# A change to a kernel

A Trainium2 kernel in raw Bass. Each change is traced through the code before it is run; then its result is given, and at the end why.

## The inputs

From the reference program:

~~~python
kernel_name = 'mk_audio_tower_d1_tok_audfeat512_r4_936d05'
~~~

The reference program's inputs, by name, type and shape:

~~~text
x: float32 [64, 32, 250]
L0_tok_W_ve: float32 [128, 32]
L0_tok_b_ve: float32 [128]
L0_tok_W_lin: float32 [128, 128]
L0_tok_b_lin: float32 [128]
L0_attn_w_qkv: float32 [384, 128]
L0_attn_w_out: float32 [128, 128]
L0_attn_b_out: float32 [128]
L0_ffn_attn_w: float32 [128, 1]
L0_ffn_attn_b: float32 [1]
L0_ffn_gate_w: float32 [128, 8]
L0_ffn_gate_b: float32 [8]
L0_ffn_w1: float32 [8, 128, 512]
L0_ffn_b1: float32 [8, 512]
L0_ffn_w2: float32 [8, 512, 128]
L0_ffn_b2: float32 [8, 128]
~~~

## The kernel

This version passes the check below. Parts that the changes do not touch are left out, as marked.

~~~python
import math
from contextlib import ExitStack
import numpy as np
import concourse.bass as bass
from concourse import mybir
F32 = mybir.dt.float32
BF16 = mybir.dt.bfloat16
U32 = mybir.dt.uint32
ALU = mybir.AluOpType
ACT = mybir.ActivationFunctionType
AX_X = mybir.AxisListType.X
B, C, T = 64, 32, 250
D = 128
NH, HD = 8, 16
E, HID, TOPK = 8, 512, 2
P = 125
NT = T // P
U = 4
G = B // U
HC = HID // D
VW = HD + 1
RING = 4
ALPHA = 0.1
LAMBDA = -math.log(0.9)
Q_SCALE = 1.0 / (math.sqrt(HD) * LAMBDA)
EPS = 1e-5
ROWS_DOT, ROWS_MAX = 3 * HD, 96
ROW_K, ROW_1, ROW_M = ROWS_MAX, ROWS_MAX + 1, ROWS_MAX + 2
ROWS_ALL = ROWS_MAX + 4
HG = 4
CG = D // HG
# ... lines 32 to 48 left out
        self.first, self.u = first, u
    def plus(self, k):
        carry, u = divmod(self.u + k, U)
        return Row(self.first + U * carry if carry else self.first, u)
# ... lines 53 to 55 left out
    def count(self, each=1, upto=None):
        upto = each if upto is None else upto
        return self.first * each + (self.u * each + upto)
# ... lines 59 to 64 left out
    def after(self, k):
        return not self.static or self.first + self.u - k >= 0
def run_pipeline(eng, iteration):
    for i in range(-4, U):
        iteration(Row(0, 0).plus(i))
    with eng.Fori(U, B - 2 * U, U) as first:
        for u in range(U):
            iteration(Row(first, u))
    for i in range(B - 2 * U, B + 2):
        iteration(Row(0, 0).plus(i))
def dma_count(row, each):
    return 16 * each * (row.first // U + 1) if row.static else row.first * (16 * each // U) + 16 * each
def smooths_next(row):
    return row.exists and row.u == U - 1 and (not row.static or row.first + U < B)
def attention_phase(nc, h_all, xt_all, sg_all, consts, x, W_ve, W_lin_T, b_ve, b_lin, w_qkv_T,
                    w_out_T, b_out, attn_w, gate_w):
    with ExitStack() as ctx:
        def sb(name, shape, dt=F32):
            return ctx.enter_context(nc.sbuf_tensor(name, shape, dt))
        def sem(name):
            return ctx.enter_context(nc.semaphore(name))
        def bank(name):
            return ctx.enter_context(nc.psum_tensor(name, [D, 512], F32))
        ps_s = [bank(f"ps_s{i}") for i in range(2)]
        ps_st = [bank(f"ps_st{i}") for i in range(2)]
        ps_in = bank("ps_in")
        ps_qk = bank("ps_qk")
        ps_o = bank("ps_o")
        ps_tail = bank("ps_tail")
        ps_max = ps_tail[:, 0:P].bitcast(BF16)[:, 0:P]
        identf = sb("identf", [D, D])
        identb = sb("identb", [D, D], BF16)
        diag = sb("diag", [D, NT, P], BF16)
        stacks = sb("stacks", [D, RING, 2, NH, T], BF16)
# ... lines 99 to 102 left out
        keep = sb("keep", [D, 1])
# ... lines 104 to 107 left out
        w_att = sb("w_att", [D, 4, D])
# ... lines 109 to 113 left out
        h_in = sb("h_in", [D, NT, D])
        st1, st2 = sb("st1", [D, NT, 6]), sb("st2", [D, NT, 6])
        mv1, mv2 = sb("mv1", [D, NT, 2]), sb("mv2", [D, NT, 2])
        ve1, ve2 = sb("ve1", [D, 2, NT]), sb("ve2", [D, 2, NT])
        rs1, rs2 = sb("rs1", [D, 2, NT]), sb("rs2", [D, 2, NT])
        xn1, xn2 = sb("xn1", [D, NT, D]), sb("xn2", [D, NT, D])
        x1t = sb("x1t", [D, T])
        parts = sb("parts", [D, 4, T], BF16)
# ... lines 122 to 126 left out
        o_sb = sb("o_sb", [D, 2, T])
        o_rec = sb("o_rec", [D, NT, NH])
        o_n = sb("o_n", [D, NT, NH, HD])
        ot = o_sb[:, 0, :]
        spare = xt_all[:, B - 8:B, :, :].rearrange("p b a t -> p (b a t)").bitcast(F32)
        const = spare[:, 0:D + NT * P + 2 * T]
        at0 = D + NT * P + 2 * T
# ... lines 134 to 136 left out
        w_q_raw = spare[:, at0 + 3 * D:at0 + 4 * D]
        w_ve_wide = spare[:, at0 + 4 * D:at0 + 5 * D]
        b_ve_col = spare[:, at0 + 5 * D:at0 + 5 * D + 1]
        scratch = [nc.dram_tensor(f"scratch{i}", (6, D, T), BF16, kind="Internal").ap() for i in range(2)]
        s_parts = [sem(f"parts_in_dram{i}") for i in range(RING)]
        s_const, s_w, s_x = sem("consts_loaded"), sem("weights_loaded"), sem("x_loaded")
        s_stack = [sem(f"stack_in_place{i}") for i in range(RING)]
        s_mrow = [sem(f"max_rows_in_place{i}") for i in range(RING)]
        s_prep, s_pv, s_pw = sem("prepared_vector"), sem("prepared_pool"), sem("embedding_product")
# ... lines 146 to 153 left out
        (s_s, s_max, s_mh, s_ml, s_mt, s_mr, s_st, s_exp, s_pvp) = (sem(n) for n in (
            "scores", "score_max", "max_hi", "max_lo", "max_turned", "max_rows", "scores_t",
            "exp_done", "pv_product"))
# ... lines 157 to 169 left out
        def _(sp):
# ... lines 171 to 180 left out
            sp.dma_start(w_att[:, 1:3, :], w_qkv_T[:, D:3 * D].rearrange("p (a d) -> p a d", a=2)).then_inc(s_w, 16)
            sp.dma_start(w_att[:, 3, :], w_out_T).then_inc(s_w, 16)
            sp.dma_start(wrf[:, 0:1], attn_w).then_inc(s_w, 16)
            sp.dma_start(wrf[:, 1:1 + E], gate_w).then_inc(s_w, 16)
            sp.wait_ge(s_keep, 2 + 2 * RING)
            def max_rows(row):
                sp.wait_ge(s_mr, row.count())
                sp.dma_start(stacks[ROW_M:ROW_M + 2, row.u, 0, :, :].rearrange("r h (t p) -> r (h t) p", t=NT),
                             mxt[:]).then_inc(s_mrow[row.u], 16)
            def stack(row):
                sp.wait_ge(s_qkh, row.count())
                sp.wait_ge(s_qkl, row.count())
                place = scratch[row.u % 2]
                for first in range(3):
                    sp.dma_start(place[2 * first:2 * first + 2].rearrange("g p t -> p g t"),
                                 parts[:, first:first + 2, :]).then_inc(s_parts[row.u], 16)
                sp.wait_ge(s_parts[row.u], dma_count(row, 3))
                for which in range(2):
                    src = place[3 * which:3 * which + 3]
                    sp.dma_start(stacks[0:ROWS_DOT, row.u, which, :, :],
                                 src.rearrange("g (d h) t -> g d (h t)", d=HD)).then_inc(s_stack[row.u], 16)
            def iteration(i):
                emb, new, nxt = i.plus(4), i.plus(3), i.plus(1)
                if nxt.exists:
                    max_rows(nxt)
                if new.exists:
                    stack(new)
                if smooths_next(emb):
                    sp.wait_ge(s_diff, emb.first // U + 1)
                    sp.dma_start(x_raw[:], x_group(emb.first // U + 1)).then_inc(s_x, 16)
            run_pipeline(sp, iteration)
        @block.gpsimd
        def _(pool):
            pool.memset(power[:], -0.5).then_inc(s_pv, 1)
            pool.memset(v_sb[:], 1.0).then_inc(s_pv, 1)
            pool.wait_ge(s_pv, 2)
            pool.wait_ge(s_w, 16 * 10)
            pool.wait_ge(s_pw, 2)
            def embed_out(row):
                pool.wait_ge(s_hraw, row.count())
                if row.after(1):
                    pool.wait_ge(s_xn1, row.plus(-1).count(NT))
                    pool.wait_ge(s_hres, row.plus(-1).count())
                pool.tensor_tensor(h_in[0:P, :, :], h_raw[0:P, :, :], wide(bias_in[0:P, :]), ALU.add).then_inc(s_hin, 1)
            def keep_residual(row):
                pool.wait_ge(s_hin, row.count())
                pool.tensor_tensor(h_all[0:P, row.index, :].rearrange("p (t d) -> p t d", t=NT), h_in[0:P, :, :],
                                   wide(b_out_row[0:P, :]), ALU.add).then_inc(s_hres, 1)
            def deviation(row, ve, rs, s_var, s_pow, s_rs):
                pool.wait_ge(s_var, row.count(2))
                pool.tensor_tensor(rs[0:P, 0, :], ve[0:P, 0, :], power[0:P, :], ALU.pow).then_inc(s_pow, 1)
                pool.wait_ge(s_pow, row.count())
                pool.tensor_tensor(rs[0:P, 1, :], ve[0:P, 1, :], rs[0:P, 0, :], ALU.mult).then_inc(s_rs, 1)
            def iteration(i):
                emb, old = i.plus(4), i.plus(-1)
                if emb.exists:
                    embed_out(emb)
                    deviation(emb, ve1, rs1, s_ve1, s_rp1, s_rs1)
                if old.exists:
                    deviation(old, ve2, rs2, s_ve2, s_rp2, s_rs2)
                if emb.exists:
                    keep_residual(emb)
            run_pipeline(pool, iteration)
        @block.scalar
        def _(act):
            act.wait_ge(s_pv, 2)
            def embed_out(row):
                act.wait_ge(s_emb, row.count())
                if row.after(1):
                    act.wait_ge(s_hin, row.plus(-1).count())
                act.copy(h_raw[0:P, :, :].rearrange("p t d -> p (t d)"), ps_in[0:P, 0:NT * D]).then_inc(s_hraw, 1)
            def normed(row, src, rs, xn, s_rs, s_turned, s_done):
                act.wait_ge(s_rs, row.count())
                if row.after(1):
                    act.wait_ge(s_turned, row.plus(-1).count())
                for t in range(NT):
                    act.activation(xn[0:P, t, :], src(t), ACT.Identity, bias=rs[0:P, 1, t:t + 1],
                                   scale=rs[0:P, 0, t:t + 1]).then_inc(s_done, 1)
            def norm1_out(row):
                act.wait_ge(s_x1t, row.count())
                if row.after(1):
                    act.wait_ge(s_v, row.plus(-1).count())
                act.copy(x1t[:], ps_in[:, 0:T]).then_inc(s_x1e, 1)
            def qk_hi(row):
                act.wait_ge(s_qk, row.count())
                if row.after(1):
                    act.wait_ge(s_parts[(row.u - 1) % RING], dma_count(row.plus(-1), 3))
                act.copy(parts[:, 1:3, :], ps_qk[:, 0:2 * T].rearrange("p (a t) -> p a t", a=2)).then_inc(s_qkh, 1)
            def v_out(row):
                act.wait_ge(s_v, row.count())
                act.copy(v_sb[0:P, row.u, :, :, 0:HD],
                         ps_in[0:P, 0:NT * D].rearrange("p (t h d) -> p t h d", t=NT, h=NH)).then_inc(s_vsb, 1)
            def exps(row, h):
                act.wait_ge(s_st, row.count(NH, h + 1))
                if h % HG == 0 and row.after(1):
                    act.wait_ge(s_pvp, row.plus(-1).count(2, h // HG + 1))
                act.activation(pt[0:P, h, :, :].rearrange("p a t -> p (a t)"),
                               ps_st[h % 2][0:P, 0:NT * T], ACT.Exp, scale=LAMBDA).then_inc(s_exp, 1)
            def max_out(row):
                act.wait_ge(s_mt, row.count())
                if row.after(1):
                    act.wait_ge(s_mrow[(row.u - 1) % RING], dma_count(row.plus(-1), 1))
                act.copy(mxt[:], ps_max[0:2 * NH * NT, :]).then_inc(s_mr, 1)
            def o_out(row):
                act.wait_ge(s_pvp, row.count(2))
                if row.after(1):
                    act.wait_ge(s_prj, row.plus(-1).count())
                act.copy(o_sb[:].rearrange("p g t -> p (g t)"), ps_o[:, 0:2 * T]).then_inc(s_oev, 1)
            def o_turned_out(row):
                act.wait_ge(s_ot, row.count())
                act.copy(ot, ps_tail[:, 0:T]).then_inc(s_otb, 1)
            def norm2_hi(row):
                act.wait_ge(s_x2t, row.count())
                act.copy(xt_all[:, row.index, 0, :], ps_tail[:, 0:T]).then_inc(s_x2h, 1)
            def iteration(i):
                emb, new, nxt, old, done = i.plus(4), i.plus(3), i.plus(1), i.plus(-1), i.plus(-2)
                for h in range(NH):
                    if i.exists:
                        exps(i, h)
                    if h == 0 and nxt.exists:
                        max_out(nxt)
                    if h == 0 and new.exists:
                        norm1_out(new)
                    if h == 1 and old.exists:
                        o_out(old)
                    if h == 1 and done.exists:
                        norm2_hi(done)
                    if h == 2 and new.exists:
                        qk_hi(new)
                    if h == 3 and new.exists:
                        v_out(new)
                    if h == 4 and emb.exists:
                        embed_out(emb)
                    if h == 5 and old.exists:
                        o_turned_out(old)
                    if h == 6 and emb.exists:
                        normed(emb, lambda t: h_in[0:P, t, :], rs1, xn1, s_rs1, s_x1t, s_xn1)
                    if h == 7 and old.exists:
                        normed(old, lambda t: h_all[0:P, old.index, t * D:(t + 1) * D], rs2, xn2, s_rs2, s_x2t, s_xn2)
            run_pipeline(act, iteration)
        @block.vector
        def _(dve):
            dve.memset(keep[:], 1.0 - ALPHA).then_inc(s_prep, 1)
            dve.memset(x_diff[:, 0:1], 0.0).then_inc(s_prep, 1)
            dve.memset(w_emb[:], 0.0).then_inc(s_prep, 1)
            dve.memset(ps_o[:], 0.0).then_inc(s_prep, 1)
            dve.wait_ge(s_const, 32)
            dve.tensor_copy(identb[:], identf[:]).then_inc(s_keep, 1)
            dve.tensor_copy(diag[:].rearrange("p a t -> p (a t)"), const[:, D:D + NT * P]).then_inc(s_keep, 1)
            for which in range(2):
                at = D + NT * P + which * T
                for r in range(RING):
                    dve.tensor_copy(stacks[:, r, which, :, :], wide(const[:, at:at + T], NH)).then_inc(s_keep, 1)
            dve.wait_ge(s_w, 16 * 10)
            dve.tensor_scalar(w_att[:, 0, :], w_q_raw, Q_SCALE, None, ALU.mult).then_inc(s_wv, 1)
# ... lines 336 to 339 left out
            dve.wait_ge(s_pw, 1)
            dve.wait_ge(s_prep, 4)
            dve.tensor_tensor(bias_in[:], ps_in[:, D:2 * D], b_lin_row, ALU.add).then_inc(s_pw, 1)
            for q in range(U):
                r = slice(q * C, (q + 1) * C)
                dve.tensor_scalar(w_emb[r, q, :], ps_in[r, 0:D], ALPHA / 2, None, ALU.mult).then_inc(s_pw, 1)
            def smooth(group, last_row):
                dve.wait_ge(s_x, group * 16 + 16)
                dve.tensor_tensor(x_diff[:, 1:T], x_raw[:, 1:T], x_raw[:, 0:T - 1], ALU.subtract).then_inc(s_diff, 1)
                dve.wait_ge(s_diff, group + 1)
                dve.tensor_scalar(starts[:], x_diff[:, 0:T:T - 1], 1.0 / ALPHA, None, ALU.mult).then_inc(s_ends, 1)
                dve.wait_ge(s_ends, group * 3 + 1)
                kept = keep[:].broadcast_to([D, T - 1])
                dve.tensor_tensor_scan(x_left[:, 1:T], kept, x_diff[:, 1:T], starts[:, 0:1],
                                       ALU.mult, ALU.add).then_inc(s_scan, 1)
                dve.tensor_copy(x_left[:, 0:1], starts[:, 0:1]).then_inc(s_ends, 1)
                dve.wait_ge(s_scan, group * 2 + 1)
                dve.tensor_tensor_scan(x_diff[:, T - 2::-1], kept, x_diff[:, T - 2::-1], starts[:, 1:2],
                                       ALU.mult, ALU.add).then_inc(s_scan, 1)
                dve.tensor_copy(x_diff[:, T - 1:T], starts[:, 1:2]).then_inc(s_ends, 1)
                dve.wait_ge(s_scan, group * 2 + 2)
                dve.wait_ge(s_ends, group * 3 + 3)
                if last_row is not None:
                    dve.wait_ge(s_emb, last_row.count())
                dve.tensor_tensor(x_sum[:], x_left[:], x_diff[:], ALU.add).then_inc(s_smooth, 1)
                dve.wait_ge(s_smooth, group * 2 + 1)
                dve.memset(x_diff[:, 0:1], 0.0).then_inc(s_smooth, 1)
            def score_max(row, h):
                dve.wait_ge(s_s, row.count(NH, h + 1))
                if h == 0 and row.after(1):
                    dve.wait_ge(s_ml, row.plus(-1).count())
                dve.tensor_reduce(mx[0:P, h * NT:(h + 1) * NT],
                                  ps_s[h % 2][0:P, 0:NT * T].rearrange("p (a t) -> p a t", a=NT),
                                  AX_X, ALU.max).then_inc(s_max, 1)
# ... lines 374 to 380 left out
            def stats(row, src, st, s_stat):
                for t in range(NT):
                    dve.bn_stats(st[0:P, t, :], src(t)).then_inc(s_stat, 1)
            def aggregate(row, st, mv, ve, s_agg, s_var):
                for t in range(NT):
                    dve.bn_aggr(mv[0:P, t, :], st[0:P, t, :]).then_inc(s_agg, 1)
                dve.wait_ge(s_agg, row.count(NT))
                dve.tensor_scalar(ve[0:P, 0, :], mv[0:P, :, 1], EPS, None, ALU.add).then_inc(s_var, 1)
                dve.tensor_scalar(ve[0:P, 1, :], mv[0:P, :, 0], -1.0, None, ALU.mult).then_inc(s_var, 1)
            def low(row, dst, psum, hi, s_hi, s_lo):
                dve.wait_ge(s_hi, row.count())
                dve.tensor_tensor(dst, psum, hi, ALU.subtract).then_inc(s_lo, 1)
# ... lines 393 to 399 left out
            def residual(row):
                dve.wait_ge(s_prj, row.count())
                dve.wait_ge(s_hres, row.count())
                h = h_all[0:P, row.index, :]
                dve.tensor_tensor(h, ps_tail[0:P, 0:NT * D], h, ALU.add).then_inc(s_h2, 1)
            def router_out(row):
                dve.wait_ge(s_sg, row.count())
                dve.tensor_copy(sg_all[0:P, row.index, :, :].rearrange("p t e -> p (t e)"),
                                ps_tail[0:P, 0:NT * (1 + E)]).then_inc(s_sgo, 1)
            smooth(0, None)
            def iteration(i):
                emb, new, mid, old, done = i.plus(4), i.plus(3), i.plus(2), i.plus(-1), i.plus(-2)
                for h in range(NH):
                    if h == 4 and old.exists:
                        o_normed(old)
                    if h == 5 and emb.exists:
                        dve.wait_ge(s_hin, emb.count())
                        stats(emb, lambda t: h_in[0:P, t, :], st1, s_st1)
                        dve.wait_ge(s_st1, emb.count(NT))
                    if h == 7 and old.exists:
                        dve.wait_ge(s_h2, old.count())
                    if mid.exists:
                        score_max(mid, h)
                    if h == 2 and done.exists:
                        low(done, xt_all[:, done.index, 1, :], ps_tail[:, 0:T], xt_all[:, done.index, 0, :],
                            s_x2h, s_x2l)
                    if h == 2 and new.exists:
                        low(new, parts[:, 0:4:3, :], ps_qk[:, 0:2 * T].rearrange("p (a t) -> p a t", a=2),
                            parts[:, 1:3, :], s_qkh, s_qkl)
                    if h == 3 and done.exists:
                        router_out(done)
                    if h == 5 and emb.exists:
                        aggregate(emb, st1, mv1, ve1, s_ag1, s_ve1)
                    if h == 6 and old.exists:
                        residual(old)
                    if h == 7 and old.exists:
                        stats(old, lambda t: h_all[0:P, old.index, t * D:(t + 1) * D], st2, s_st2)
                        dve.wait_ge(s_st2, old.count(NT))
                    if h == 7 and mid.exists:
                        max_parts(mid)
                    if h == 7 and old.exists:
                        aggregate(old, st2, mv2, ve2, s_ag2, s_ve2)
                    if h == 7 and smooths_next(emb):
                        smooth(emb.first // U + 1, emb)
            run_pipeline(dve, iteration)
        @block.tensor
        def _(pe):
            pe.wait_ge(s_w, 16 * 10)
            pe.matmul(ps_in[:, 0:D], w_ve_wide, w_linT, start=True, stop=True)
            pe.wait_ge(s_wv, 4)
            pe.matmul(ps_in[:, D:2 * D], b_ve_wide, w_linT, start=True, stop=True).then_inc(s_pw, 1)
            pe.wait_ge(s_pw, 2 + U)
            pe.wait_ge(s_keep, 2 + 2 * RING)
            def embed(row):
                if row.u == 0:
                    pe.wait_ge(s_smooth, row.first // U * 2 + 1)
                if row.after(1):
                    pe.wait_ge(s_vsb, row.plus(-1).count())
                for t in range(NT):
                    last = pe.matmul(ps_in[0:P, t * D:(t + 1) * D], x_sum[:, t * P:(t + 1) * P],
                                     w_emb[:, row.u, :], start=True, stop=True)
                last.then_inc(s_emb, 1)
            def turn(dst, src):
                for t in range(NT):
                    last = pe.transpose(dst[:, t * P:(t + 1) * P], src(t), identf[0:P, 0:P])
                return last
            def turn_norm1(row):
                pe.wait_ge(s_xn1, row.count(NT))
                turn(ps_in, lambda t: xn1[0:P, t, :]).then_inc(s_x1t, 1)
            def qk(row):
                pe.wait_ge(s_x1e, row.count())
                if row.after(1):
                    pe.wait_ge(s_qkl, row.plus(-1).count())
                for a in range(2):
                    last = pe.matmul(ps_qk[:, a * T:(a + 1) * T], w_att[:, a, :], x1t[:], start=True, stop=True)
                last.then_inc(s_qk, 1)
            def values(row):
                for t in range(NT):
                    last = pe.matmul(ps_in[0:P, t * D:(t + 1) * D], x1t[:, t * P:(t + 1) * P], w_att[:, 2, :],
                                     start=True, stop=True)
                last.then_inc(s_v, 1)
            def scores(row, h):
                if h == 0:
                    pe.wait_ge(s_stack[row.u], dma_count(row, 2))
                if h >= 2 or row.after(1):
                    pe.wait_ge(s_max, row.count(NH, h - 1))
                for t in range(NT):
                    last = pe.matmul(ps_s[h % 2][0:P, t * T:(t + 1) * T], head(0, row, h, ROWS_MAX, t * P, P),
                                     head(1, row, h, ROWS_MAX, 0, T), start=True, stop=True)
                last.then_inc(s_s, 1)
            def turn_max(row):
                pe.wait_ge(s_ml, row.count())
                if row.after(3):
                    pe.wait_ge(s_h2, row.plus(-3).count())
                pe.transpose(ps_max[0:2 * NH * NT, :], mxp[0:P, :, :].rearrange("p a h -> p (a h)"),
                             identb[0:P, 0:P]).then_inc(s_mt, 1)
            def scores_t(row, h):
                if h == 0:
                    pe.wait_ge(s_mrow[row.u], dma_count(row, 1))
                if h >= 2 or row.after(1):
                    pe.wait_ge(s_exp, row.count(NH, h - 1))
                for t in range(NT):
                    dst = ps_st[h % 2][0:P, t * T:(t + 1) * T]
                    pe.matmul(dst, head(1, row, h, ROWS_ALL, t * P, P), head(0, row, h, ROWS_ALL, 0, T),
                              start=True, stop=True)
                    last = pe.matmul(dst[:, t * P:(t + 1) * P], identb[0:P, 0:P], diag[0:P, t, :],
                                     start=False, stop=True, skip_group_check=True)
                last.then_inc(s_st, 1)
            def weigh(row, g):
                pe.wait_ge(s_exp, row.count(NH, HG * (g + 1)))
                if g == 0:
                    pe.wait_ge(s_vsb, row.count())
                    if row.after(1):
                        pe.wait_ge(s_oev, row.plus(-1).count())
                for k in range(NT):
                    for j in range(HG):
                        last = pe.matmul(ps_o[CG * j:CG * j + VW, g * T:(g + 1) * T],
                                         v_sb[0:P, row.u, k, HG * g + j, :], pt[0:P, HG * g + j, k, :],
                                         start=(k == 0), stop=(k == NT - 1))
                last.then_inc(s_pvp, 1)
            def turn_to_tokens(row):
                if row.after(1):
                    pe.wait_ge(s_sgo, row.plus(-1).count())
                pe.wait_ge(s_oev, row.count())
                for t in range(NT):
                    for g in range(2):
                        last = pe.transpose(ps_tail[0:P, (2 * t + g) * D:(2 * t + g + 1) * D],
                                            o_sb[:, g, t * P:(t + 1) * P], identf[:])
                last.then_inc(s_oq, 1)
            def turn_o(row):
                pe.wait_ge(s_on, row.count())
                turn(ps_tail, lambda t: o_n[0:P, t, :, :].rearrange("p h d -> p (h d)")).then_inc(s_ot, 1)
            def project(row):
                pe.wait_ge(s_otb, row.count())
                for t in range(NT):
                    last = pe.matmul(ps_tail[0:P, t * D:(t + 1) * D], ot[:, t * P:(t + 1) * P], w_att[:, 3, :],
                                     start=True, stop=True)
                last.then_inc(s_prj, 1)
            def turn_norm2(row):
                if row.plus(3).exists:
                    pe.wait_ge(s_mr, row.plus(3).count())
                pe.wait_ge(s_xn2, row.count(NT))
                turn(ps_tail, lambda t: xn2[0:P, t, :]).then_inc(s_x2t, 1)
            def router(row):
                pe.wait_ge(s_x2l, row.count())
                for t in range(NT):
                    dst = ps_tail[0:P, t * (1 + E):(t + 1) * (1 + E)]
                    for n, (part, w) in enumerate(((0, wrh), (0, wrl), (1, wrh))):
                        last = pe.matmul(dst, xt_all[:, row.index, part, t * P:(t + 1) * P], w[:],
                                         start=(n == 0), stop=(n == 2))
                last.then_inc(s_sg, 1)
            def iteration(i):
                emb, new, mid, nxt, old, done = (i.plus(k) for k in (4, 3, 2, 1, -1, -2))
                for h in range(NH):
                    if i.exists:
                        scores_t(i, h)
                    if mid.exists:
                        scores(mid, h)
                    if h == 0 and nxt.exists:
                        turn_max(nxt)
                    if h == 0 and new.exists:
                        turn_norm1(new)
                    if h == 1 and old.exists:
                        weigh(old, 1)
                    if h == 1 and done.exists:
                        turn_norm2(done)
                    if h == 1 and new.exists:
                        qk(new)
                    if h == 2 and new.exists:
                        values(new)
                    if h == 3 and done.exists:
                        router(done)
                    if h == 3 and old.exists:
                        turn_to_tokens(old)
                    if h == 3 and emb.exists:
                        embed(emb)
                    if h == 4 and old.exists:
                        turn_o(old)
                    if h == 5 and i.exists:
                        weigh(i, 0)
                    if h == 6 and old.exists:
                        project(old)
            run_pipeline(pe, iteration)
def experts_phase(nc, h_all, xt_all, sg_all, consts, attn_b, gate_b, w1, b1, w2, b2, out):
    with ExitStack() as ctx:
        def sb(name, shape, dt=F32):
            return ctx.enter_context(nc.sbuf_tensor(name, shape, dt))
        def sem(name):
            return ctx.enter_context(nc.semaphore(name))
        def bank(name):
            return ctx.enter_context(nc.psum_tensor(name, [D, 512], F32))
# ... lines 591 to 642 left out
        def _(sp):
            sp.dma_start(const[:], consts[:, 0:D]).then_inc(s_c, 16)
            sp.dma_start(attn_b_col[:], attn_b.partition_broadcast(B)).then_inc(s_c, 16)
            sp.dma_start(gate_b_row[:], gate_b.partition_broadcast(B)).then_inc(s_c, 16)
            sp.dma_start(b1f[:], b1).then_inc(s_c, 16)
            sp.dma_start(b2f[:], b2).then_inc(s_c, 16)
            for e in range(E):
                if e >= 2:
                    sp.wait_ge(s_cast, 2 * (e - 1))
                sp.dma_start(w1f[:, e % 2, :], w1[e]).then_inc(s_w[e % 2], 16)
                sp.dma_start(w2f[:, e % 2, :, :], w2[e].rearrange("(c p) o -> p c o", p=D)).then_inc(s_w[e % 2], 16)
            sp.wait_ge(s_rv, 16)
            sp.dma_start(chosen[:], top_i[:, 0:TOPK]).then_inc(s_idx, 16)
            with sp.Fori(0, B, 1) as b:
                sp.wait_ge(s_o, b + 1)
                sp.dma_start(out[b].rearrange("(t p) d -> p t d", p=P),
                             out_sb[0:P, :].rearrange("p (t d) -> p t d", t=NT)).then_inc(s_w_out, 16)
            sp.wait_ge(s_w_out, 16 * B)
        @block.gpsimd
        def _(pool):
            pool.memset(ones[:], 1.0).then_inc(s_cast_ones, 1)
            for e in range(E):
                pool.memset(iota[:, e:e + 1], float(e))
            pool.memset(small[:, 8:9], 0.0).then_inc(s_cast_ones, 1)
# ... lines 667 to 844 left out
    def row(b, first=False, last=False):
# ... lines 846 to 853 left out
    row(0, first=True)
# ... lines 855 to 859 left out
def bass_audio_tower(nc, consts, x, W_ve, W_lin_T, b_ve, b_lin, w_qkv_T, w_out_T, b_out,
                     attn_w, attn_b, gate_w, gate_b, w1, b1, w2, b2, out):
    with ExitStack() as ctx:
        h_all = ctx.enter_context(nc.sbuf_tensor("h_all", [D, B, NT * D], F32))
        xt_all = ctx.enter_context(nc.sbuf_tensor("xt_all", [D, B, 2, T], BF16))
        sg_all = ctx.enter_context(nc.sbuf_tensor("sg_all", [D, B, NT, 1 + E], F32))
# ... lines 866 to 868 left out
_INS = ["x", "W_ve", "W_lin_T", "b_ve", "b_lin", "w_qkv_T", "w_out_T", "b_out", "attn_w", "attn_b",
        "gate_w", "gate_b", "w1", "b1", "w2", "b2"]
def kernel(x, L0_tok_W_ve, L0_tok_b_ve, L0_tok_W_lin, L0_tok_b_lin, L0_attn_w_qkv, L0_attn_w_out,
# ... lines 872 to 876 left out
    qk = qkv[:2 * D].reshape(2, NH, HD, D).transpose(0, 2, 1, 3).reshape(2 * D, D)
# ... lines 878 to 887 left out
    for name, a in laid_out.items():
        a = np.ascontiguousarray(a)
        arrays[f"in_{name}"] = a
        args.append(nc.dram_tensor(f"in_{name}", a.shape, mybir.dt.from_np(a.dtype), kind="ExternalInput").ap())
    args.append(nc.dram_tensor("out_h", (B, T, D), F32, kind="ExternalOutput").ap())
# ... lines 893 to 896 left out
~~~

## The check

Each version is built for the chip and then run in the instruction-level simulator with its race detector on. The run must end, and the outputs must be finite and agree with the reference within bounds. A version can fail by a data race, a semaphore race, a deadlock, NaN or inf, wrong values, a read of memory that it has not written, or a refusal by the build. The simulator fills memory that was never written with NaN and refuses most reads of bytes that still belong to an earlier tile.

## Change 1, to the kernel above

~~~diff
--- before.py
+++ after.py
@@ -88,10 +88,12 @@
         ps_s = [bank(f"ps_s{i}") for i in range(2)]
         ps_st = [bank(f"ps_st{i}") for i in range(2)]
         ps_in = bank("ps_in")
+        ps_x1 = ps_in[:, 2 * D:4 * D]
+        ps_max = ps_x1[:, 0:P].bitcast(BF16)[:, 0:P]
         ps_qk = bank("ps_qk")
         ps_o = bank("ps_o")
+        ps_x2 = ps_o[:, 2 * D:4 * D]
         ps_tail = bank("ps_tail")
-        ps_max = ps_tail[:, 0:P].bitcast(BF16)[:, 0:P]
         identf = sb("identf", [D, D])
         identb = sb("identb", [D, D], BF16)
         diag = sb("diag", [D, NT, P], BF16)
@@ -127,7 +129,7 @@
         o_sb = sb("o_sb", [D, 2, T])
         o_rec = sb("o_rec", [D, NT, NH])
         o_n = sb("o_n", [D, NT, NH, HD])
-        ot = o_sb[:, 0, :]
+        ot = sb("ot", [D, T])
         spare = xt_all[:, B - 8:B, :, :].rearrange("p b a t -> p (b a t)").bitcast(F32)
         const = spare[:, 0:D + NT * P + 2 * T]
         at0 = D + NT * P + 2 * T
@@ -137,7 +139,7 @@
         w_q_raw = spare[:, at0 + 3 * D:at0 + 4 * D]
         w_ve_wide = spare[:, at0 + 4 * D:at0 + 5 * D]
         b_ve_col = spare[:, at0 + 5 * D:at0 + 5 * D + 1]
-        scratch = [nc.dram_tensor(f"scratch{i}", (6, D, T), BF16, kind="Internal").ap() for i in range(2)]
+        scratch = [nc.dram_tensor(f"scratch{i}", (4, D, T), BF16, kind="Internal").ap() for i in range(2)]
         s_parts = [sem(f"parts_in_dram{i}") for i in range(RING)]
         s_const, s_w, s_x = sem("consts_loaded"), sem("weights_loaded"), sem("x_loaded")
         s_stack = [sem(f"stack_in_place{i}") for i in range(RING)]
@@ -187,20 +189,20 @@
                 sp.wait_ge(s_mr, row.count())
                 sp.dma_start(stacks[ROW_M:ROW_M + 2, row.u, 0, :, :].rearrange("r h (t p) -> r (h t) p", t=NT),
                              mxt[:]).then_inc(s_mrow[row.u], 16)
-            def stack(row):
+            def parts_out(row):
                 sp.wait_ge(s_qkh, row.count())
                 sp.wait_ge(s_qkl, row.count())
-                place = scratch[row.u % 2]
-                for first in range(3):
-                    sp.dma_start(place[2 * first:2 * first + 2].rearrange("g p t -> p g t"),
-                                 parts[:, first:first + 2, :]).then_inc(s_parts[row.u], 16)
-                sp.wait_ge(s_parts[row.u], dma_count(row, 3))
-                for which in range(2):
-                    src = place[3 * which:3 * which + 3]
-                    sp.dma_start(stacks[0:ROWS_DOT, row.u, which, :, :],
-                                 src.rearrange("g (d h) t -> g d (h t)", d=HD)).then_inc(s_stack[row.u], 16)
+                sp.dma_start(scratch[row.u % 2].rearrange("g p t -> p g t"), parts[:]).then_inc(s_parts[row.u], 16)
+            def stack(row):
+                sp.wait_ge(s_parts[row.u], dma_count(row, 1))
+                for which, to, first, n in ((0, 0, 0, 2), (1, 0, 2, 1), (0, 2, 1, 1), (1, 1, 2, 2)):
+                    sp.dma_start(stacks[to * HD:(to + n) * HD, row.u, which, :, :],
+                                 scratch[row.u % 2][first:first + n].rearrange("g (d h) t -> g d (h t)", d=HD)
+                                 ).then_inc(s_stack[row.u], 16)
             def iteration(i):
                 emb, new, nxt = i.plus(4), i.plus(3), i.plus(1)
+                if new.exists:
+                    parts_out(new)
                 if nxt.exists:
                     max_rows(nxt)
                 if new.exists:
@@ -232,13 +234,13 @@
                 pool.wait_ge(s_pow, row.count())
                 pool.tensor_tensor(rs[0:P, 1, :], ve[0:P, 1, :], rs[0:P, 0, :], ALU.mult).then_inc(s_rs, 1)
             def iteration(i):
-                emb, old = i.plus(4), i.plus(-1)
+                emb, done = i.plus(4), i.plus(-2)
                 if emb.exists:
                     embed_out(emb)
+                if done.exists:
+                    deviation(done, ve2, rs2, s_ve2, s_rp2, s_rs2)
+                if emb.exists:
                     deviation(emb, ve1, rs1, s_ve1, s_rp1, s_rs1)
-                if old.exists:
-                    deviation(old, ve2, rs2, s_ve2, s_rp2, s_rs2)
-                if emb.exists:
                     keep_residual(emb)
             run_pipeline(pool, iteration)
         @block.scalar
@@ -260,11 +262,11 @@
                 act.wait_ge(s_x1t, row.count())
                 if row.after(1):
                     act.wait_ge(s_v, row.plus(-1).count())
-                act.copy(x1t[:], ps_in[:, 0:T]).then_inc(s_x1e, 1)
+                act.copy(x1t[:], ps_x1[:, 0:T]).then_inc(s_x1e, 1)
             def qk_hi(row):
                 act.wait_ge(s_qk, row.count())
                 if row.after(1):
-                    act.wait_ge(s_parts[(row.u - 1) % RING], dma_count(row.plus(-1), 3))
+                    act.wait_ge(s_parts[(row.u - 1) % RING], dma_count(row.plus(-1), 1))
                 act.copy(parts[:, 1:3, :], ps_qk[:, 0:2 * T].rearrange("p (a t) -> p a t", a=2)).then_inc(s_qkh, 1)
             def v_out(row):
                 act.wait_ge(s_v, row.count())
@@ -281,49 +283,53 @@
                 if row.after(1):
                     act.wait_ge(s_mrow[(row.u - 1) % RING], dma_count(row.plus(-1), 1))
                 act.copy(mxt[:], ps_max[0:2 * NH * NT, :]).then_inc(s_mr, 1)
-            def o_out(row):
-                act.wait_ge(s_pvp, row.count(2))
-                if row.after(1):
-                    act.wait_ge(s_prj, row.plus(-1).count())
-                act.copy(o_sb[:].rearrange("p g t -> p (g t)"), ps_o[:, 0:2 * T]).then_inc(s_oev, 1)
+            def o_out(row, g):
+                act.wait_ge(s_pvp, row.count(2, g + 1))
+                if row.after(1):
+                    act.wait_ge(s_oq, row.plus(-1).count())
+                act.copy(o_sb[:, g, :], ps_o[:, 0:T]).then_inc(s_oev, 1)
             def o_turned_out(row):
                 act.wait_ge(s_ot, row.count())
-                act.copy(ot, ps_tail[:, 0:T]).then_inc(s_otb, 1)
+                if row.after(1):
+                    act.wait_ge(s_prj, row.plus(-1).count())
+                act.copy(ot[:], ps_tail[:, 0:T]).then_inc(s_otb, 1)
             def norm2_hi(row):
                 act.wait_ge(s_x2t, row.count())
-                act.copy(xt_all[:, row.index, 0, :], ps_tail[:, 0:T]).then_inc(s_x2h, 1)
+                act.copy(xt_all[:, row.index, 0, :], ps_x2[:, 0:T]).then_inc(s_x2h, 1)
             def iteration(i):
                 emb, new, nxt, old, done = i.plus(4), i.plus(3), i.plus(1), i.plus(-1), i.plus(-2)
                 for h in range(NH):
                     if i.exists:
                         exps(i, h)
-                    if h == 0 and nxt.exists:
+                    if h == 0 and new.exists:
+                        qk_hi(new)
+                    if h == 0 and emb.exists:
+                        embed_out(emb)
+                    if h == 2 and old.exists:
+                        o_out(old, 1)
+                    if h == 2 and nxt.exists:
                         max_out(nxt)
-                    if h == 0 and new.exists:
-                        norm1_out(new)
-                    if h == 1 and old.exists:
-                        o_out(old)
-                    if h == 1 and done.exists:
-                        norm2_hi(done)
-                    if h == 2 and new.exists:
-                        qk_hi(new)
                     if h == 3 and new.exists:
                         v_out(new)
+                    if h == 3 and done.exists:
+                        normed(done, lambda t: h_all[0:P, done.index, t * D:(t + 1) * D], rs2, xn2, s_rs2, s_x2t, s_xn2)
                     if h == 4 and emb.exists:
-                        embed_out(emb)
+                        normed(emb, lambda t: h_in[0:P, t, :], rs1, xn1, s_rs1, s_x1t, s_xn1)
+                    if h == 5 and i.exists:
+                        o_out(i, 0)
+                    if h == 5 and done.exists:
+                        norm2_hi(done)
                     if h == 5 and old.exists:
                         o_turned_out(old)
                     if h == 6 and emb.exists:
-                        normed(emb, lambda t: h_in[0:P, t, :], rs1, xn1, s_rs1, s_x1t, s_xn1)
-                    if h == 7 and old.exists:
-                        normed(old, lambda t: h_all[0:P, old.index, t * D:(t + 1) * D], rs2, xn2, s_rs2, s_x2t, s_xn2)
+                        norm1_out(emb)
             run_pipeline(act, iteration)
         @block.vector
         def _(dve):
             dve.memset(keep[:], 1.0 - ALPHA).then_inc(s_prep, 1)
             dve.memset(x_diff[:, 0:1], 0.0).then_inc(s_prep, 1)
             dve.memset(w_emb[:], 0.0).then_inc(s_prep, 1)
-            dve.memset(ps_o[:], 0.0).then_inc(s_prep, 1)
+            dve.memset(ps_o[:, 0:T], 0.0).then_inc(s_prep, 1)
             dve.wait_ge(s_const, 32)
             dve.tensor_copy(identb[:], identf[:]).then_inc(s_keep, 1)
             dve.tensor_copy(diag[:].rearrange("p a t -> p (a t)"), const[:, D:D + NT * P]).then_inc(s_keep, 1)
@@ -343,20 +349,23 @@
             for q in range(U):
                 r = slice(q * C, (q + 1) * C)
                 dve.tensor_scalar(w_emb[r, q, :], ps_in[r, 0:D], ALPHA / 2, None, ALU.mult).then_inc(s_pw, 1)
-            def smooth(group, last_row):
+            kept = keep[:].broadcast_to([D, T - 1])
+            def differences(group):
                 dve.wait_ge(s_x, group * 16 + 16)
                 dve.tensor_tensor(x_diff[:, 1:T], x_raw[:, 1:T], x_raw[:, 0:T - 1], ALU.subtract).then_inc(s_diff, 1)
                 dve.wait_ge(s_diff, group + 1)
                 dve.tensor_scalar(starts[:], x_diff[:, 0:T:T - 1], 1.0 / ALPHA, None, ALU.mult).then_inc(s_ends, 1)
+            def average_forward(group):
                 dve.wait_ge(s_ends, group * 3 + 1)
-                kept = keep[:].broadcast_to([D, T - 1])
                 dve.tensor_tensor_scan(x_left[:, 1:T], kept, x_diff[:, 1:T], starts[:, 0:1],
                                        ALU.mult, ALU.add).then_inc(s_scan, 1)
                 dve.tensor_copy(x_left[:, 0:1], starts[:, 0:1]).then_inc(s_ends, 1)
+            def average_backward(group):
                 dve.wait_ge(s_scan, group * 2 + 1)
                 dve.tensor_tensor_scan(x_diff[:, T - 2::-1], kept, x_diff[:, T - 2::-1], starts[:, 1:2],
                                        ALU.mult, ALU.add).then_inc(s_scan, 1)
                 dve.tensor_copy(x_diff[:, T - 1:T], starts[:, 1:2]).then_inc(s_ends, 1)
+            def both_averages(group, last_row):
                 dve.wait_ge(s_scan, group * 2 + 2)
                 dve.wait_ge(s_ends, group * 3 + 3)
                 if last_row is not None:
@@ -405,42 +414,55 @@
             def router_out(row):
                 dve.wait_ge(s_sg, row.count())
                 dve.tensor_copy(sg_all[0:P, row.index, :, :].rearrange("p t e -> p (t e)"),
-                                ps_tail[0:P, 0:NT * (1 + E)]).then_inc(s_sgo, 1)
-            smooth(0, None)
+                                ps_x2[0:P, 0:NT * (1 + E)]).then_inc(s_sgo, 1)
+            differences(0)
+            average_forward(0)
+            average_backward(0)
+            both_averages(0, None)
             def iteration(i):
                 emb, new, mid, old, done = i.plus(4), i.plus(3), i.plus(2), i.plus(-1), i.plus(-2)
                 for h in range(NH):
+                    if h == 0 and done.exists:
+                        dve.wait_ge(s_h2, done.count())
+                    if h == 1 and done.exists:
+                        dve.wait_ge(s_st2, done.count(NT))
+                    if h == 3 and emb.exists:
+                        dve.wait_ge(s_st1, emb.count(NT))
+                    if mid.exists:
+                        score_max(mid, h)
+                    if h == 0 and done.exists:
+                        stats(done, lambda t: h_all[0:P, done.index, t * D:(t + 1) * D], st2, s_st2)
+                    if h == 1 and done.exists:
+                        aggregate(done, st2, mv2, ve2, s_ag2, s_ve2)
+                    if h == 1 and new.exists:
+                        low(new, parts[:, 0:4:3, :], ps_qk[:, 0:2 * T].rearrange("p (a t) -> p a t", a=2),
+                            parts[:, 1:3, :], s_qkh, s_qkl)
+                    if h == 2 and emb.exists:
+                        dve.wait_ge(s_hin, emb.count())
+                        stats(emb, lambda t: h_in[0:P, t, :], st1, s_st1)
+                    if h == 3 and emb.exists:
+                        aggregate(emb, st1, mv1, ve1, s_ag1, s_ve1)
                     if h == 4 and old.exists:
                         o_normed(old)
-                    if h == 5 and emb.exists:
-                        dve.wait_ge(s_hin, emb.count())
-                        stats(emb, lambda t: h_in[0:P, t, :], st1, s_st1)
-                        dve.wait_ge(s_st1, emb.count(NT))
+                    if h == 5 and done.exists:
+                        low(done, xt_all[:, done.index, 1, :], ps_x2[:, 0:T], xt_all[:, done.index, 0, :],
+                            s_x2h, s_x2l)
                     if h == 7 and old.exists:
-                        dve.wait_ge(s_h2, old.count())
-                    if mid.exists:
-                        score_max(mid, h)
-                    if h == 2 and done.exists:
-                        low(done, xt_all[:, done.index, 1, :], ps_tail[:, 0:T], xt_all[:, done.index, 0, :],
-                            s_x2h, s_x2l)
-                    if h == 2 and new.exists:
-                        low(new, parts[:, 0:4:3, :], ps_qk[:, 0:2 * T].rearrange("p (a t) -> p a t", a=2),
-                            parts[:, 1:3, :], s_qkh, s_qkl)
-                    if h == 3 and done.exists:
+                        residual(old)
+                    if h == 7 and done.exists:
                         router_out(done)
-                    if h == 5 and emb.exists:
-                        aggregate(emb, st1, mv1, ve1, s_ag1, s_ve1)
-                    if h == 6 and old.exists:
-                        residual(old)
-                    if h == 7 and old.exists:
-                        stats(old, lambda t: h_all[0:P, old.index, t * D:(t + 1) * D], st2, s_st2)
-                        dve.wait_ge(s_st2, old.count(NT))
                     if h == 7 and mid.exists:
                         max_parts(mid)
-                    if h == 7 and old.exists:
-                        aggregate(old, st2, mv2, ve2, s_ag2, s_ve2)
-                    if h == 7 and smooths_next(emb):
-                        smooth(emb.first // U + 1, emb)
+                    if smooths_next(emb):
+                        group = emb.first // U + 1
+                        if h == 2:
+                            differences(group)
+                        if h == 3:
+                            average_forward(group)
+                        if h == 5:
+                            average_backward(group)
+                        if h == 6:
+                            both_averages(group, emb)
             run_pipeline(dve, iteration)
         @block.tensor
         def _(pe):
@@ -453,8 +475,8 @@
             def embed(row):
                 if row.u == 0:
                     pe.wait_ge(s_smooth, row.first // U * 2 + 1)
-                if row.after(1):
-                    pe.wait_ge(s_vsb, row.plus(-1).count())
+                if row.after(2):
+                    pe.wait_ge(s_vsb, row.plus(-2).count())
                 for t in range(NT):
                     last = pe.matmul(ps_in[0:P, t * D:(t + 1) * D], x_sum[:, t * P:(t + 1) * P],
                                      w_emb[:, row.u, :], start=True, stop=True)
@@ -464,8 +486,10 @@
                     last = pe.transpose(dst[:, t * P:(t + 1) * P], src(t), identf[0:P, 0:P])
                 return last
             def turn_norm1(row):
+                if row.after(3):
+                    pe.wait_ge(s_mr, row.plus(-3).count())
                 pe.wait_ge(s_xn1, row.count(NT))
-                turn(ps_in, lambda t: xn1[0:P, t, :]).then_inc(s_x1t, 1)
+                turn(ps_x1, lambda t: xn1[0:P, t, :]).then_inc(s_x1t, 1)
             def qk(row):
                 pe.wait_ge(s_x1e, row.count())
                 if row.after(1):
@@ -474,6 +498,8 @@
                     last = pe.matmul(ps_qk[:, a * T:(a + 1) * T], w_att[:, a, :], x1t[:], start=True, stop=True)
                 last.then_inc(s_qk, 1)
             def values(row):
+                if row.plus(1).exists:
+                    pe.wait_ge(s_hraw, row.plus(1).count())
                 for t in range(NT):
                     last = pe.matmul(ps_in[0:P, t * D:(t + 1) * D], x1t[:, t * P:(t + 1) * P], w_att[:, 2, :],
                                      start=True, stop=True)
@@ -489,8 +515,8 @@
                 last.then_inc(s_s, 1)
             def turn_max(row):
                 pe.wait_ge(s_ml, row.count())
-                if row.after(3):
-                    pe.wait_ge(s_h2, row.plus(-3).count())
+                if row.plus(2).exists:
+                    pe.wait_ge(s_x1e, row.plus(2).count())
                 pe.transpose(ps_max[0:2 * NH * NT, :], mxp[0:P, :, :].rearrange("p a h -> p (a h)"),
                              identb[0:P, 0:P]).then_inc(s_mt, 1)
             def scores_t(row, h):
@@ -509,18 +535,18 @@
                 pe.wait_ge(s_exp, row.count(NH, HG * (g + 1)))
                 if g == 0:
                     pe.wait_ge(s_vsb, row.count())
-                    if row.after(1):
-                        pe.wait_ge(s_oev, row.plus(-1).count())
+                if g == 1 or row.after(1):
+                    pe.wait_ge(s_oev, row.count(2, g))
                 for k in range(NT):
                     for j in range(HG):
-                        last = pe.matmul(ps_o[CG * j:CG * j + VW, g * T:(g + 1) * T],
+                        last = pe.matmul(ps_o[CG * j:CG * j + VW, 0:T],
                                          v_sb[0:P, row.u, k, HG * g + j, :], pt[0:P, HG * g + j, k, :],
                                          start=(k == 0), stop=(k == NT - 1))
                 last.then_inc(s_pvp, 1)
             def turn_to_tokens(row):
                 if row.after(1):
-                    pe.wait_ge(s_sgo, row.plus(-1).count())
-                pe.wait_ge(s_oev, row.count())
+                    pe.wait_ge(s_h2, row.plus(-1).count())
+                pe.wait_ge(s_oev, row.count(2))
                 for t in range(NT):
                     for g in range(2):
                         last = pe.transpose(ps_tail[0:P, (2 * t + g) * D:(2 * t + g + 1) * D],
@@ -536,14 +562,14 @@
                                      start=True, stop=True)
                 last.then_inc(s_prj, 1)
             def turn_norm2(row):
-                if row.plus(3).exists:
-                    pe.wait_ge(s_mr, row.plus(3).count())
+                if row.after(1):
+                    pe.wait_ge(s_sgo, row.plus(-1).count())
                 pe.wait_ge(s_xn2, row.count(NT))
-                turn(ps_tail, lambda t: xn2[0:P, t, :]).then_inc(s_x2t, 1)
+                turn(ps_x2, lambda t: xn2[0:P, t, :]).then_inc(s_x2t, 1)
             def router(row):
                 pe.wait_ge(s_x2l, row.count())
                 for t in range(NT):
-                    dst = ps_tail[0:P, t * (1 + E):(t + 1) * (1 + E)]
+                    dst = ps_x2[0:P, t * (1 + E):(t + 1) * (1 + E)]
                     for n, (part, w) in enumerate(((0, wrh), (0, wrl), (1, wrh))):
                         last = pe.matmul(dst, xt_all[:, row.index, part, t * P:(t + 1) * P], w[:],
                                          start=(n == 0), stop=(n == 2))
@@ -555,30 +581,30 @@
                         scores_t(i, h)
                     if mid.exists:
                         scores(mid, h)
-                    if h == 0 and nxt.exists:
+                    if h == 0 and emb.exists:
+                        embed(emb)
+                    if h == 1 and nxt.exists:
                         turn_max(nxt)
-                    if h == 0 and new.exists:
-                        turn_norm1(new)
                     if h == 1 and old.exists:
                         weigh(old, 1)
-                    if h == 1 and done.exists:
-                        turn_norm2(done)
-                    if h == 1 and new.exists:
-                        qk(new)
                     if h == 2 and new.exists:
                         values(new)
-                    if h == 3 and done.exists:
-                        router(done)
                     if h == 3 and old.exists:
                         turn_to_tokens(old)
-                    if h == 3 and emb.exists:
-                        embed(emb)
-                    if h == 4 and old.exists:
+                    if h == 4 and done.exists:
+                        turn_norm2(done)
+                    if h == 4 and i.exists:
+                        weigh(i, 0)
+                    if h == 5 and emb.exists:
+                        turn_norm1(emb)
+                    if h == 5 and old.exists:
                         turn_o(old)
-                    if h == 5 and i.exists:
-                        weigh(i, 0)
                     if h == 6 and old.exists:
                         project(old)
+                    if h == 6 and done.exists:
+                        router(done)
+                    if h == 7 and emb.exists:
+                        qk(emb)
             run_pipeline(pe, iteration)
 def experts_phase(nc, h_all, xt_all, sg_all, consts, attn_b, gate_b, w1, b1, w2, b2, out):
     with ExitStack() as ctx:
~~~

### Trace

1. The hunks in order.
 - PSUM: `ps_x1 = ps_in[:, 256:512]`, `ps_max` moves into it, and `ps_x2 = ps_o[:, 256:512]`.
 - `ot` becomes its own [128, 250] F32 tile.
 - `scratch` shrinks from 6 to 4 planes.
 - SP: `stack` splits into `parts_out` (one DMA on `s_parts`) and `stack` (four DMAs on `s_stack[row.u]`).
 - Pool: `deviation` of norm 2 moves from `old` to `done`.
 - ACT: `norm1_out` reads `ps_x1`, the `s_parts` wait becomes `dma_count(..., 1)`, `o_out` runs per group g, and the iteration is reordered.
 - DVE: the memset of `ps_o` covers 0:T, `smooth` is cut into four pieces, and the iteration is reordered.
 - PE: waits change in `embed`, `turn_norm1`, `values`, `turn_max`, `weigh`, `turn_to_tokens` and `turn_norm2`, and the iteration is reordered.

2. PSUM shapes. `ps_x1` and `ps_x2` are 256 fp32 columns each, 1024 bytes, and T = 250 fits. `ps_max` writes 32 partitions of bf16 at columns 256 on. The router writes 18 columns. `weigh` now uses `ps_o[..., 0:T]` for both groups, so the memset of 0:T covers the unwritten partitions that `o_out` reads. Shapes close.

3. `ot` grows SBUF by 1000 bytes per partition. Growth is small and the total cannot be formed from the printed lines.

4. Do the parts land in the same stack rows? The old scratch held p0,p1,p1,p2,p2,p3; `which` 0 took p0,p1,p1 and `which` 1 took p2,p2,p3. The new tuples give `which` 0 scratch[0:2] at rows 0:32 and scratch[1] at 32:48, and `which` 1 scratch[2] at 0:16 and scratch[2:4] at 16:48. Same rows, so the mapping closes.

5. Counts on `s_parts`: one DMA per row. `stack` waits `dma_count(row, 1)`: row 0 waits 16, row 4 waits 32. `qk_hi` uses each = 1 as well. Closed.

6. Counts on `s_stack`. The loop `for which, to, first, n in ((0, 0, 0, 2), (1, 0, 2, 1), (0, 2, 1, 1), (1, 1, 2, 2))` issues four DMAs, each `.then_inc(s_stack[row.u], 16)`, so each row adds 64 where it added 32. The consumer is `scores`: `pe.wait_ge(s_stack[row.u], dma_count(row, 2))`. That line is in no hunk. Static row 0 waits 16*2*1 = 32, while all four DMAs bring 64. Row 4 (same slot) waits 64 (from the register form, 4*8+32), which row 0's DMAs alone have supplied; 128 are needed. Row 60 waits 512, where 1024 are needed and 960 are there from the fifteen rows before. So from row 4 on the wait holds back nothing of its own row.

7. Does another line order these DMAs before the read? In iteration i SP issues `stack(i+3)`; in i+1 PE runs `scores` of that row at h = 0. SP's next waits are `s_qkh`, `s_qkl`, `s_mr`, `s_parts` and, where `smooths_next(emb)` holds, `s_diff`, none about `s_stack`. PE's other waits just before `scores(mid, 0)` are `s_mrow` and `s_exp` in `scores_t`, `s_x1e` and `s_qkl` in the preceding `qk`, and `s_max` of the row before. None follows the completion of the stack DMAs. The issuing queue gives no help: the Trainium skill's DMA page says that DMAs on one engine are not ordered and that only the full completion increment means the data landed.

8. What is read. `head(0, row, h, ROWS_MAX, ...)` is a left-out helper, but ROWS_MAX = 96 and the dot rows 0:48 are the ones these DMAs write. For row 0, rows 32:48 of `which` 0 are written by the third DMA and rows 16:48 of `which` 1 by the fourth, while the matmul may start at 32. For row 4 all of it may still hold row 0's parts. This is an SBUF write by DMA and a read by PE with nothing between them. It also makes the wait of 32 one that any of the four increments can help to meet, so a semaphore report is a rival label.

9. `scratch` reuse. `parts_out(row+2)` overwrites `scratch[row.u % 2]`, which `stack(row)` reads. One ordering formerly ran through PE's full wait on `s_stack`; with the half count that path no longer covers the reads.

10. Is the stack slot overwritten while still read? `stack(i+3)` writes slot (i-1) % 4. Its `parts_out` waits `s_qkh`, and ACT runs `qk_hi(new)` after `exps(i, 0)`, which waits `scores_t(i, 0)`, behind every `scores_t(i-1, h)` in PE order. Closed on that side.

11. Bank `ps_in`. At h = 0 PE runs `embed(emb)` and ACT `embed_out(emb)` reads columns 0:256. At h = 1 `turn_max(nxt)` writes columns 256 on, after `s_ml` and `s_x1e` of row i+3; neither covers `s_hraw` of row i+4, and `scores_t(i, 1)` only waits for the exps of row i-1. ACT's read and PE's write share the bank and quadrant 0 unordered. The Trainium skill's PSUM page says that such a pair collides even at different columns. Likewise `values(new)` waits `s_hraw` but not `max_out(nxt)`. These are possible bank conflicts that depend on timing.

12. Bank `ps_o`. `norm2_hi(done)` follows `o_out(i, 0)` on ACT, so it comes after `weigh(i, 0)` when i exists. `router_out(done)` precedes `max_parts(mid)` on DVE, and the next `turn_max` waits `s_ml` ahead of `weigh(old, 1)`. Closed in the steady state; at i = 63 there is no `turn_max`, so `weigh(62, 1)` has no printed wait for `s_sgo`.

13. Deadlock? `differences` at h = 2 needs the x DMA, which SP issues after `max_out(nxt)` and `low(new)` at DVE h = 1; both precede it. `weigh` g = 1 waits `s_oev` 2*row+1, supplied by `o_out(i, 0)` at ACT h = 5 of the iteration before. `qk_hi(new)` needs `qk` from the previous iteration's h = 7. No cycle appears.

14. Weighing: the half count in `scores` ranks first, because it applies on every row from the first scores on. The forecast is a data race on `stacks`, with the bank sharing of `ps_in` pointing to the same class and a semaphore race as the nearest alternative.

Verdict before the run: it fails with a data race (chance of passing: 4 in 100).

### Result

The version failed with a semaphore race.

~~~text
SemaphoreRace: PE (I-2810) waits for semaphore $107 stack_in_place0 >= 32, which can be met by SP (I-70) (incremented it to 16), SP (I-71) (incremented it to 32) and also by SP (I-72) (incremented it to 48), SP (I-73) (incremented it to 64): on hardware the wait may pass after either.
~~~

## Trying a fix

Step 6 found this fault. PE (I-2810) is the `scores` wait on `stack_in_place0`; 32 is row 0's old two-DMA count. SP (I-70) to (I-73) are its four DMAs, reaching 64. `scores` must therefore count four.

~~~diff
--- before.py
+++ after.py
@@ -507,5 +507,5 @@
             def scores(row, h):
                 if h == 0:
-                    pe.wait_ge(s_stack[row.u], dma_count(row, 2))
+                    pe.wait_ge(s_stack[row.u], dma_count(row, 4))
                 if h >= 2 or row.after(1):
                     pe.wait_ge(s_max, row.count(NH, h - 1))
~~~

Row 0 now waits for 64, row 4 for 128 and row 60 for 1024, each exactly what has been issued. The next use of a slot or scratch half follows a later `qk`, behind that wait in PE order, so no later increment can stand in. `stack` never waits for its own `scores`, so no deadlock is added. The remaining risk is the bank sharing of steps 11 and 12, whose bytes are disjoint, should the check count whole banks. Chance of passing: 86 in 100.

The patched version failed with a data race.

~~~text
PsumBankConflict: PSUM bank conflict (core 0): Activation READ(ps_in) and the earlier PE WRITE(ps_in) both use PSUM bank 4, partitions 0-31, and nothing orders them: the earlier instruction is PE instruction #47 and engine Activation is only synchronized with PE instructions through #44. Two engines may not access one 2048-byte PSUM bank within the same 32-partition quadrant at the same time, reads included and whether or not their bytes overlap (here partitions 0-31 on PE and 0-124 on Activation): the bank is one single-ported RAM per partition and the hardware does not arbitrate. On trn2 the NEFF runs to completion and NRT reports TRAINIUM_NC_ERROR_TYPE_PSUM_COLLISION (NRT_EXEC_COMPLETED_WITH_ERR, code 1004), a colliding read can return corrupted data and a colliding Activation or DVE write is mostly dropped; measured for every pairing of a PE write, an Activation read or write and a DVE read or write in one block, clean across quadrants and across banks. Order the two with a semaphore wait, or put them on different banks. (neuron-cc's scheduler fences such pairs, in a pass concour
~~~

### A second try, on top of the first

The first fault is gone; a second that it hid now shows. PE instruction #47 writes `ps_in` on partitions 0-31, the height of `turn_max`'s output; the Activation read of partitions 0-124 is likely `embed_out`. The change moved `ps_max` into that bank. `turn_max` waits for `s_ml` and `s_x1e`, neither covering `embed_out` of row+3, so only columns are disjoint, as step 11 saw. Two more openings exist. `values` does not wait for `max_out` of row-2. In `ps_o`, `weigh` g = 1 is kept behind `router_out` of row-2 only by the next row's `turn_max`, which is missing for rows 62 and 63. The repair supplies `s_hraw`, `s_mr` and `s_sgo` waits at those three PE writers, keeping the new placement. The message is cut after the passage on neuron-cc's scheduler.

~~~diff
--- before.py
+++ after.py
@@ -501,4 +501,6 @@
                 if row.plus(1).exists:
                     pe.wait_ge(s_hraw, row.plus(1).count())
+                if row.after(2):
+                    pe.wait_ge(s_mr, row.plus(-2).count())
                 for t in range(NT):
                     last = pe.matmul(ps_in[0:P, t * D:(t + 1) * D], x1t[:, t * P:(t + 1) * P], w_att[:, 2, :],
@@ -518,4 +520,6 @@
                 if row.plus(2).exists:
                     pe.wait_ge(s_x1e, row.plus(2).count())
+                if row.plus(3).exists:
+                    pe.wait_ge(s_hraw, row.plus(3).count())
                 pe.transpose(ps_max[0:2 * NH * NT, :], mxp[0:P, :, :].rearrange("p a h -> p (a h)"),
                              identb[0:P, 0:P]).then_inc(s_mt, 1)
@@ -536,4 +540,6 @@
                 if g == 0:
                     pe.wait_ge(s_vsb, row.count())
+                if g == 1 and row.after(2):
+                    pe.wait_ge(s_sgo, row.plus(-2).count())
                 if g == 1 or row.after(1):
                     pe.wait_ge(s_oev, row.count(2, g))
~~~

In `ps_in` the order becomes `embed`, `embed_out`, `turn_max`, `max_out`, `values`, `v_out`, `turn_norm1`, `norm1_out`, each behind the one before. In `ps_o`, `router_out` now precedes `weigh` g = 1 at the end too. Every awaited count comes from one engine. Deadlock is the new risk: `embed_out` needs PE only up to h = 0, `max_out` up to h = 1 plus `scores_t` at h = 2, and the router ran an iteration earlier, so none should close. Chance of passing: 88 in 100.

The patched version passed the check.

The pass confirms the count of four together with the three added waits; no run tested the `s_mr` or `s_sgo` wait alone, and the patched version was not run on a chip. The patch cures both faults and keeps the new PSUM placement. It gives up the overlap of `turn_max` with `embed_out`, and of `values` with `max_out`. Naming `embed_out` as the reader was an inference from the partitions, marked as likely. Counting the matmuls and transposes of the printed PE code from 1 bears it out: #44 is the last matmul of `embed` for row 3, whose `s_emb` the reader waits for, and #47 is the `turn_max` of row 0. The second try names the wrong row for `ps_o`: what holds `weigh` g = 1 of a row behind `router_out` is the `turn_max` of `row.plus(2)`, not of the next row, and that is the one missing for rows 62 and 63. That argument also rests on `max_parts`, whose lines are left out, raising `s_ml`.

## Why change 1 failed

A wait that relies on a count of DMA increments is safe only if every DMA increment that it does not count is ordered after the wait, or after the increments that it counts. Before the change, `dma_count(row, 2)` counted both DMAs of `stack`, so none was left over. The four new DMAs are ordered neither way among themselves. The Trainium skill's DMA page says that DMAs in flight that share a semaphore can fill a count before the wanted data has landed. So a chip is harmed too: the matmul can read `stacks` rows before their parts arrive. No run shows that read.

The second rule is in the second message: two engines need an order within one PSUM bank and quadrant, even for disjoint bytes. Before the change `ps_max` lay in `ps_tail`, where `turn_max` waited for `s_h2` of `row.plus(-3)` and `turn_norm2` for `s_mr`. Its move into `ps_in` dropped that order and put nothing in its place against `embed_out`.

The trace in hindsight. Steps 6 to 9 found the first cause with correct arithmetic; the label failed in step 14, "a data race on `stacks`", with "a semaphore race as the nearest alternative". Step 8 had already noted a wait "that any of the four increments can help to meet", which is the fault that the first message reports. It was assumed that the read would be reported first, yet the PE meets the ambiguous wait at h == 0 before the matmul that reads `stacks`.

Step 6 derives row 4's 64 from the register form. Row 4's scores run in the first loop at i = 2, and the static form gives the same 64.

Step 11 called the sharing of `ps_in` "possible bank conflicts that depend on timing". The run after the first try reported such a conflict: the check asks for an order, not for an overlap in time. Step 12's gap also touches `weigh(63, 1)`; the patched version closes it with a wait on `s_sgo` of `row.plus(-2)`, though no message showed that place.

To carry over. When a change alters how many DMAs increment a semaphore per row, recompute every wait on it; if it leaves out a DMA that is ordered neither after the wait nor after the DMAs that it counts, expect the semaphore race at the wait before the data race at the read. When it moves a tile into another PSUM bank, look for an order between each pair of accesses that two engines make to that bank in one quadrant, disjoint columns included.
